# A change to a kernel

A Trainium2 kernel in raw Bass. Each change is traced through the code before it is run; then its result is given, and at the end why.

## The kernel

This version passes the check below. Parts that the changes do not touch are left out, as marked.

~~~python
from contextlib import ExitStack
import numpy as np
import concourse.bass as bass
from concourse import mybir
F32 = mybir.dt.float32
BF16 = mybir.dt.bfloat16
ALU = mybir.AluOpType
ACT = mybir.ActivationFunctionType
AX = mybir.AxisListType
P = 128
B, T, D = 8, 128, 128
BT = B * T
# ... lines 13 to 20 left out
NK = NM * 16
# ... lines 22 to 25 left out
NS = 16
XH = 8
# ... lines 28 to 32 left out
PACKS = {
    "first": [("w_qkvgb", 3 * D + 2 * H), ("gate_bias", 2), ("xT", BT), ("ident", P)],
    "early": [("w_out0", D), ("wq0", D), ("wk0", D), ("wv0", D), ("wo0", D), ("bq0", 1), ("bk0", 1),
              ("bv0", 1), ("mask_k", NK), ("mask_v", D), ("ctxT", B * TC)],
    "fold": [("wq1T", XH * D), ("wk1T", XH * D), ("wv1T", XH * D), ("wo1", XH * D), ("bq1", XH), ("bv1", XH)],
    "late": [("w1", FF), ("b1", NF), ("theta", NF), ("w_re", NF), ("w_im", NF), ("w2", NF * D), ("w_in", 2 * DI),
             ("b_in", 2 * NH), ("w_x", NH * 2 * NS), ("w_dt", NH * DI), ("b_dt", NH), ("w_out", NH * D),
             ("a_log", NH * NS), ("d_skip", NH), ("b_x", 1), ("g_lat", 1), ("be_lat", 1), ("g_med", 1), ("be_med", 1),
             ("w_r", D), ("w_k", D), ("w_v", D), ("mu_r", 1), ("mu_k", 1),
             ("pick", 2 * NS)],
# ... lines 43 to 65 left out
def decoder(nc, first, x, early, context, fold, late, rows, out):
    with ExitStack() as ctx:
        sems = {}
        def S(name):
            name = RIDES[name][0] if name in RIDES else name
            if name not in sems:
                sems[name] = ctx.enter_context(nc.semaphore(name))
            return sems[name]
# ... lines 74 to 83 left out
        def W(name):
            pack, at, w = where[name]
            return tiles[pack][:, at:at + w]
        row_in = sb("rows_in", [P, len(ROWS), D])
        pick = sb("pick_wide", [3 * 2 * NS, NS, P], BF16)
# ... lines 89 to 92 left out
        key0 = sb("key0", [P, B, NK])
# ... lines 94 to 97 left out
        fold_qk = sb("fold_qk", [P, XH, D])
        fold_vo = sb("fold_vo", [P, XH, D])
        fold_bq = sb("fold_bq", [P, XH])
# ... lines 101 to 115 left out
        neg_a = sb("neg_a", [P, NH, NS])
# ... lines 117 to 145 left out
        def bank(k, n=1):
            return ps[:, k * BANK:(k + n) * BANK]
# ... lines 148 to 205 left out
        s3_banks = (0, 4, 6, 2)
        s3_th, s3_n, s3_sin, s3_cf, s3_bias = (sb(f"s3_{name}", [P, n * NF])[:] for name, n in
                                               (("th", 2), ("n", 2), ("sin", 2), ("cf", 1), ("bias", 1)))
        A = Arena()
        u4 = A(NH * BT).rearrange("p (n t) -> p n t", n=NH)
        gz = A(NH * BT).rearrange("p (n t) -> p n t", n=NH)
        dt = A(NH * BT).rearrange("p (n t) -> p n t", n=NH)
        dtu = A(NH * BT).rearrange("p (n t) -> p n t", n=NH)
        bc_parts = A(BT // 2).bitcast(BF16)
        diag_d = A(NH * P).rearrange("p (n c) -> p n c", n=NH)
        late_q = A.at
        bc_f = A(BT)
        bc_r = A(BT)
        HW = BT // 2
        NFADE, NBUF = 6, 4
        fade = A(NFADE * HW).rearrange("p (n t) -> p n t", n=NFADE)
        hist_at = A.at
        hist = A(NBUF * HW).rearrange("p (n t) -> p n t", n=NBUF)
        seen = A(NBUF * HW).rearrange("p (n t) -> p n t", n=NBUF)
        c_wide = A(NBUF * HW).rearrange("p (n t) -> p n t", n=NBUF)
        dt_e = A(NH * BT).rearrange("p (n t) -> p n t", n=NH)
        dt_l = A(3 * HW).rearrange("p (n t) -> p n t", n=3)
        yg = dt_e
        s3_ang = arena[:, hist_at:hist_at + NF * BT].rearrange("p (n t) -> p n t", n=NF)
        s3_t = c_wide.rearrange("p n t -> p (n t)").rearrange("p (n t) -> p n t", n=2)
# ... lines 231 to 237 stand in the diff
        def at_step(q):
            return q // NK4, q % NK4 // NS, q % NS
        def chain(q):
            return bank(1 + q % 3)
        def y_bank(m):
            return bank(5 if m % 2 else 0)
        def y_back(m):
            return bank((0, 5, 0, 7)[m])
        def c_ready(q):
            return S(f"c_wide{q % NBUF}"), 16 * (q // NBUF + 1)
        NU = 4 * B
        CTX_BANKS = (4, 6)
        QUERY_STEPS = [NK4 + k for k in (9, 10, 11, 13, 14, 16, 17, 19)]
        folded = [tiles["fold"][:, k * HW:(k + 1) * HW] for k in range(4)]
        lower = [arena[:, late_q + k * HW:late_q + (k + 1) * HW] for k in range(4)]
        s5_q = [folded + lower,
# ... lines 254 to 260 stand in the diff
        omm = A(2)
        xpad = arena[:, 0:B * (T + 1)].rearrange("p (b t) -> p b t", b=B)
        kact = arena[:, BT + B:2 * BT + B]
        gate6 = arena[:, 2 * BT + B:3 * BT + B]
# ... lines 265 to 270 stand in the diff
            return bank(6) if u < EARLY else bank(2 + u % 2)
# ... lines 272 to 278 stand in the diff
            return bank(7 if g == 0 and h >= 4 else 6 + h % 2)
        def within_chunk(tt, c):
            return tt(prod_a[:, 0:C, c % NR].rearrange("p j t i -> p t i j"), att[:, c].unsqueeze(2).to_broadcast([P, C, DH, C]),
                      U[:, c].unsqueeze(1).to_broadcast([P, C, DH, C]), ALU.mult)
        def substitute(tt, then, room, first_chunk, end, i):
            n, left, cs = end - first_chunk, C - 1 - i, slice(first_chunk, end)
            terms = room[:, 0:n * left * 2 * DH].rearrange("p (c t n) -> p c t n", c=n, t=left)
            then(tt(terms, low[:, cs, i + 1:, i:i + 1].to_broadcast([P, n, left, 2 * DH]),
                    X[:, cs, i:i + 1, :].to_broadcast([P, n, left, 2 * DH]), ALU.mult))
            return tt(X[:, cs, i + 1:, :], X[:, cs, i + 1:, :], terms, ALU.subtract)
        def substitute_ps(tt, then, i):
            n, left = NC - NP, C - 1 - i
            terms = sub_t[:, 0:n * left * 2 * DH].rearrange("p (c t n) -> p c t n", c=n, t=left)
            then(tt(terms, low[:, own, i + 1:, i:i + 1].to_broadcast([P, n, left, 2 * DH]),
                    X_ps[:, own, i:i + 1].to_broadcast([P, n, left, 2 * DH]), ALU.mult))
            return tt(X_ps[:, own, i + 1:], X_ps[:, own, i + 1:], terms, ALU.subtract)
        block = ctx.enter_context(nc.Block())
        @block.sync
        def _(sp):
            soon = 3 * D + 2 * H + 2 + BT // 2
            sp.dma_start(tiles["first"][:, 0:soon], first[:, 0:soon]).then_inc(S("first_in"), 16)
            sp.dma_start(tiles["first"][:, soon:], first[:, soon:]).then_inc(S("second_in"), 16)
            sp.dma_start(kv_ctx[0:TC], context).then_inc(S("ctx_in"), 16)
            sp.dma_start(tiles["fold"][:], fold).then_inc(S("fold_in"), 16)
            sp.dma_start(tiles["early"][:], early).then_inc(S("early_in"), 16)
# ... lines 304 to 306 left out
            for g in range(2):
                sp.wait_ge(S("xdbl"), g + 1)
                sp.dma_start(c_rows[:, cols(g)], bc_f[NS:2 * NS, cols(g)]).then_inc(S(f"c_stored{g}"), 16)
                for q in range(g * NK4, (g + 1) * NK4):
# ... lines 311 to 313 left out
                    sp.dma_start(c_wide[:, q % NBUF], c_rows[q % NS, cols(g)].partition_broadcast(P)).then_inc(S(f"c_wide{q % NBUF}"), 16)
# ... lines 315 to 319 left out
        def _(ve):
# ... lines 321 to 447 left out
            for c in range(NC):
# ... lines 449 to 453 left out
                if c:
                    wc = w_ps[:, c] if c < NC - NP else w_lent[:, c - (NC - NP)]
                    for g, h in enumerate(rows_i):
# ... lines 457 to 460 left out
                    for g, h in enumerate(rows_i):
                        half_join(g)
                        nc.vector.tensor_reduce(U[:, c, h], ut[:, h], AX.X, ALU.add).then_inc(S("u_ready"), 1)
                if c + 1 < NC:
                    for g, h in enumerate(rows_i):
# ... lines 466 to 470 left out
                    for g, h in enumerate(rows_i):
# ... lines 472 to 485 left out
            def key_rows(n):
                ve.wait_ge(S("key0_mm"), n + 1)
                stt(key0[:, n * HB:(n + 1) * HB],
                    bank(n)[:, 0:HB * TC].rearrange("p (b t) -> p b t", b=HB)[:, :, 0:NK], W("bk0"),
                    W("mask_k").unsqueeze(1).to_broadcast([P, HB, NK]), ALU.add, ALU.mult).then_inc(S("key0"), 1)
# ... lines 491 to 602 left out
            def drive_of(q):
                g, n, s = at_step(q)
                ve.wait_ge(S("b_mm"), q + 1)
                if s == 0 and q:
                    ve.wait_ge(S("dtu_ready"), q // NS)
# ... lines 608 to 634 left out
                nc.vector.tensor_reduce(s5_max[:, u % 2], sim, AX.X, ALU.max, negate=True).then_inc(S("sim_max"), 1)
            def inverse5(u):
                ve.wait_ge(S("exp5"), 2 * (u + 1))
                return nc.vector.reciprocal(s5_rden[:, u % 2], s5_den[:, u % 2])
            def normal5(u):
                then(inverse5(u))
                pr = s5_p[:, u % 2]
                tt(pr, pr, s5_rden[:, u % 2].unsqueeze(2).to_broadcast([P, 2, KV]), ALU.mult).then_inc(S("prob5"), 1)
            drive_of(0)
            for q in range(NQ):
                if q + 1 < NQ:
                    drive_of(q + 1)
                scan_of(q)
                if q == 0:
                    landed(3, 1, 7)
                if q == 18:
                    b_left(1).then_inc(S("bc_left"), 1)
                if q == 21:
                    ve.wait_ge(*after("bc_mid", 1))
                    b_low(1)
                if q == 31:
                    gate_turned(0)
                if q == NK4 + 3:
                    gate_turned(1)
                if q == NK4 + 5:
# ... lines 660 to 666 stand in the diff
                        shift(u)
            last = NQ - 1
            ve.wait_ge(S("scan"), NQ)
            ve.wait_ge(*c_ready(last))
            ve.wait_ge(S("seen_used"), last - NBUF + 1)
            tt(seen[:, last % NBUF], hist[:, last % NBUF], c_wide[:, last % NBUF], ALU.mult).then_inc(S("read_last"), 1)
            def add5(b):
                ve.wait_ge(S("y5_part"), 4 * (b + 1))
                if b % HB == 0:
                    ve.wait_ge(S("residual"), 7 + b // HB)
                tt(xrow[:, 1, b], out5_bank(b), xres[:, b], ALU.add).then_inc(S("y5_out"), 1)
            def stat5(b):
                ve.wait_ge(S("y5_out"), b + 1)
                then(nc.vector.bn_stats(stats[:, b], xrow[:, 1, b]))
                then(nc.vector.bn_aggr(mv[:, b], stats[:, b]))
                for first, last in PARTS:
                    if b == last - 1:
                        ts(veps[:, first:last], mv[:, first:last, 1], EPS, None, ALU.add).then_inc(S("var"), 1)
            def finish5(part):
                norm_finish(5, part, range(*PARTS[part]), sbuf_rows(1), xrow[:, 1])
            def gated_residual(part):
                first, last = PARTS[part]
                h = slice(first * T, last * T)
                ve.wait_ge(S("recept"), part + 1)
                ve.wait_ge(S("kv_mm"), last)
                then(stt(gate6[:, h], gate6[:, h], 1.0, bank(key6[part])[:, 0:(last - first) * T], ALU.add, ALU.mult))
                then(stt(xrow[:, 0, first:last], gate6[:, h].rearrange("p (b c) -> p b c", c=D), 0.5,
                         xrow[:, 1, first:last], ALU.mult, ALU.add))
            def variances6(part):
                first, last = PARTS[part]
                statistics(range(first, last), sbuf_rows(0))
                ts(veps[:, first:last], mv[:, first:last, 1], EPS, None, ALU.add).then_inc(S("var"), 1)
            def finish6(part):
                norm_finish(6, part, range(*PARTS[part]), sbuf_rows(0), xrow[:, 0])
            shift(EARLY + 1)
            for k in range(EARLY, NU):
                normal5(k)
                if k + 2 < NU:
# ... lines 705 to 717 stand in the diff
                    stat5(k // 4 - 1)
                if k == 20:
                    finish5(0)
                if k == 27:
                    gated_residual(0)
                if k == 28:
                    variances6(0)
                if k == 29:
                    finish6(0)
            finish5(1)
            add5(B - 1)
            stat5(B - 1)
            finish5(2)
            gated_residual(1)
            variances6(1)
            gated_residual(2)
            variances6(2)
            finish6(1)
            finish6(2)
        @block.gpsimd
        def _(po):
            count = [0]
            def step(ins):
                count[0] += 1
                ins.then_inc(S("pool_step"), 1)
            def join():
                po.wait_ge(S("pool_step"), count[0])
            def then(ins):
                step(ins)
# ... lines 747 to 913 left out
            for q in range(NQ - 1):
# ... lines 915 to 928 left out
                if q == NK4 + 9:
                    po.wait_ge(S("fold_bo_sum"), 1)
                    tt(fold_bo[:], fold_bo[:], row_in[:, ROWS.index("bo1")], ALU.add).then_inc(S("fold_bo"), 1)
                if q == NK4 + 5:
# ... lines 933 to 938 left out
                if q == NK4 + 13:
                    scaled_latents(0, 0)
                if q == NK4 + 16:
                    scaled_latents(0, 1)
                if q == NK4 + 22:
                    po.wait_ge(S("fold_bo"), 1)
                    residual_half(5, 0, fold_bo[:])
                if q == NK4 + 25:
# ... lines 947 to 955 left out
            for n, (w, mu) in enumerate((("w_k", "mu_k"), ("w_r", "mu_r"))):
# ... lines 957 to 965 left out
        def _(ac):
# ... lines 967 to 973 left out
            def columns_out(n, g):
                ac.wait_ge(S("turned"), (n - 1) * B + HB * (g + 1))
                act(xcol[:, g * HB:(g + 1) * HB], turned_bank(n, g).rearrange("p (b t) -> p b t", b=HB),
                    ACT.Copy).then_inc(S("xcol"), 1)
            def squared(b):
                act(sq[:, :, b], qkvt[:, 0:2 * DH, b], ACT.Square).then_inc(S("square"), 1)
            for b in range(0, B, 2):
                ac.wait_ge(S("qkv_mm"), b + 1)
                act(qkvt[:, :, b], bank(b)[:, 0:3 * D + 2 * H].rearrange("p (n h) -> p n h", h=H), ACT.Copy).then_inc(S("qkv_even"), 1)
# ... lines 983 to 993 left out
            for n, dst in enumerate((gates[:, 0:T], gates[:, T:])):
# ... lines 995 to 1002 left out
            act(k_ps, K, ACT.Copy).then_inc(S("k_ps"), 1)
            ac.wait_ge(S("w_start"), 1)
            ac.wait_ge(S("beta_v"), 1)
            act(w_ps[:, own], X[:, own, :, DH:], ACT.Copy).then_inc(S("w_ps"), 1)
            ac.wait_ge(S("late_in"), 16)
            act(pick[:], W("pick")[0:96, 0:NS].unsqueeze(2).to_broadcast([96, NS, P]), ACT.Copy).then_inc(S("pick"), 1)
            for g in range(2):
                ac.wait_ge(S("fold_qk_mm"), 4 * (g + 1))
                act(fold_qk[:, 4 * g:4 * g + 4], bank(6 + g).rearrange("p (h c) -> p h c", h=4), ACT.Copy).then_inc(S("fold_qk"), 1)
# ... lines 1012 to 1017 left out
            act(kend_ps, Kend.rearrange("p c t j -> p c j t"), ACT.Copy).then_inc(S("kend_ps"), 1)
            def raw_scores(t):
                k, n = (6, NC * t * (t + 1) // 2) if t < C - 1 else (7, 0)
                ac.wait_ge(S("att_mm"), 1 if t < C - 1 else 2)
                act(att[:, :, t, 0:t + 1], bank(k)[:, n:n + NC * (t + 1)].rearrange("p (c i) -> p c i", i=t + 1),
                    ACT.Copy).then_inc(S("att_raw"), 1)
            ac.wait_ge(S("cleared"), 4)
            ac.wait_ge(S("solved"), 1)
            act(U[:, 0], v_ps[:, 0].rearrange("p t i -> p i t"), ACT.Copy).then_inc(S("u_first"), 1)
            act(X[:, 1:NC - NP, :, 0:DH], v_ps[:, 1:NC - NP], ACT.Copy).then_inc(S("u_first"), 1)
            def outputs_out(g):
                n = (NR - g * NTAIL) * C
                ac.wait_ge(S("o_mm"), NR * (g + 1) - g * NTAIL)
                act(osb.rearrange("p (i t) -> p i t", i=DH)[:, :, g * NR * C:g * NR * C + n],
                    bank(6 + g)[:, 0:n * DH].rearrange("p (t i) -> p i t", i=DH), ACT.Copy).then_inc(S("osb"), 1)
            for c in range(NC - 1):
# ... lines 1034 to 1037 left out
                if c == NC - NP - 1:
                    ac.wait_ge(S("solved_last"), 1)
                    act(w_lent, X[:, lent, :, DH:], ACT.Copy).then_inc(S("w_ps"), 1)
                if c:
                    if c >= 3:
                        ac.wait_ge(S("u_ready"), 2 * (c - 2))
                    act(u_terms[:, c % 2, :, :, DH], X[:, c, :, 0:DH].rearrange("p t i -> p i t"), ACT.Copy).then_inc(S("u0_laid"), 1)
# ... lines 1045 to 1047 left out
                act(s_terms[:, c % 2, :, :, C], state[:, c], ACT.Copy, scale=gcum[:, c, C - 1:C]).then_inc(S("s_laid"), 1)
# ... lines 1049 to 1051 left out
            act(u_terms[:, (NC - 1) % 2, :, :, DH], X[:, NC - 1, :, 0:DH].rearrange("p t i -> p i t"), ACT.Copy).then_inc(S("u0_laid"), 1)
            table_of(ACT.Exp)
            outputs_out(1)
            for i, k in ((4, 7), (6, 5)):
                ac.wait_ge(S("o_rows_mm"), i + 2)
                act(ot.rearrange("p (n i) -> p n i", i=DH)[:, :, i:i + 2],
                    bank(k)[:, 0:2 * P].rearrange("p (i n) -> p n i", i=2), ACT.Copy).then_inc(S("o_rows_second"), 1)
            for g in range(2):
                ac.wait_ge(S("o_cols_mm"), 4 * g + 4)
                act(otT[:, 512 * g + 256:512 * (g + 1)], o_cols_bank(2 * g + 1), ACT.Copy).then_inc(S("o_cols_second"), 1)
# ... lines 1062 to 1069 left out
            def turned0(g):
                ac.wait_ge(S("probT0_mm"), HB * (g + 1))
                act(s2_pT[0:NK, g * 512:(g + 1) * 512], bank(4 + g)[0:NK], ACT.Copy).then_inc(S("probT0"), 1)
# ... lines 1073 to 1085 left out
            act(na, na, ACT.Copy, scale=-1.0).then_inc(S("neg_a"), 1)
# ... lines 1087 to 1124 left out
            for m in range(2):
                ac.wait_ge(S("turned"), 2 * B + 2 * (m + 1))
                act(xcol[:, 2 * m:2 * m + 2], bank(4 - 3 * m)[:, 0:2 * T].rearrange("p (b t) -> p b t", b=2),
                    ACT.Copy).then_inc(S("xcol"), 1)
# ... lines 1129 to 1153 left out
            def fading(q):
                g, n, s = at_step(q)
                if s == 0:
                    ac.wait_ge(S("dt"), q // NS + 1)
# ... lines 1158 to 1172 left out
            table_of(ACT.Exp)
            ac.wait_ge(S("fade_zero"), 1)
            ac.wait_ge(S("neg_a"), 2)
            fading(0)
            fading(1)
            fading(2)
            def latents_out(g):
                ac.wait_ge(S("turned"), 3 * B + HB * (g + 1))
                act(kvT[:, g * HB:(g + 1) * HB, TC:], bank(6 + g).rearrange("p (b t) -> p b t", b=HB), ACT.Identity,
                    bias=W("be_lat"), scale=W("g_lat")).then_inc(S("kvT_lat"), 1)
            def query_out(g, h):
                ac.wait_ge(S("q5_mm"), g * XH + h + 1)
                act(s5_q[g][h], query_bank(g, h), ACT.Identity,
                    bias=fold_bq[:, h:h + 1], scale=float(D) ** -0.5).then_inc(S("q5"), 1)
            def exponentials(u):
                ac.wait_ge(S("sim_max"), u + 1)
                if u >= 2:
                    ac.wait_ge(S("probT5_mm"), u - 1)
                for h in range(2):
                    act(s5_p[:, u % 2, h], sim_bank(u)[:, h * 256:h * 256 + KV], ACT.Exp, bias=s5_max[:, u % 2, h:h + 1],
                        accum_out=s5_den[:, u % 2, h:h + 1]).then_inc(S("exp5"), 1)
            def turned_out(u):
                ac.wait_ge(S("probT5_mm"), u + 1)
                if u >= 2:
                    ac.wait_ge(S("z5_mm"), u - 1)
# ... lines 1198 to 1206 stand in the diff
            def scaled5(u):
                ac.wait_ge(*after("inverse5", u + 1))
                for h in range(2):
                    ins = act(s5_p[:, u % 2, h], s5_p[:, u % 2, h], ACT.Copy, scale=s5_rden[:, u % 2, h:h + 1])
                ins.then_inc(S("prob5"), 1)
            def ahead(q):
                return min(2 * q + 3, q + 5) if q < 25 else max(29, q + 3)
            faded = 3
            for q in range(NQ):
                if q == 0:
                    step_abs(1, 6, block_of(dt_e, 1))
                    step_relu(1, 6, block_of(dt, 1))
                if q == 1:
                    step_exp(1, block_of(dt_e, 1))
                if q == 3:
                    for k in range(2):
                        ac.wait_ge(S("fold_vo_mm"), 4 * (k + 1))
                        act(fold_vo[:, 4 * k:4 * k + 4], bank(4 + k).rearrange("p (h c) -> p h c", h=4), ACT.Copy).then_inc(S("fold_vo"), 1)
                if q == 2:
                    ac.wait_ge(*after("mean_rstd3", 1))
                    for b in range(HB):
                        act(xrow[:, 1, HB + b], bank(7)[:, b * D:(b + 1) * D], ACT.Identity, bias=mean_rstd[:, HB + b:HB + b + 1],
                            scale=rstd[:, HB + b:HB + b + 1]).then_inc(S("normed"), 1)
                if q == 5:
                    columns_out(3, 1)
# ... lines 1232 to 1243 left out
                if q == 19:
                    ac.wait_ge(S("bc_left"), 2)
                    act(bc_parts[32:64, cols(1)], bc_r[32:64, cols(1)], ACT.Copy).then_inc(S("bc_mid"), 1)
# ... lines 1247 to 1251 left out
                if q % NS == 2 and q > NS:
                    y_out(q // NS - 1)
# ... lines 1254 to 1261 left out
                if q in (29, 30):
                    k = q - 29
                    ac.wait_ge(S("ctxT5_mm"), HB * (k + 1))
                    act(kvT[:, k * HB:(k + 1) * HB, 0:TC], bank(CTX_BANKS[k]).rearrange("p (b t) -> p b t", b=HB)[:, :, 0:TC],
                        ACT.Identity, bias=W("be_med"), scale=W("g_med")).then_inc(S("kvT_ctx"), 1)
                if q in (32, 33):
                    k = q - 32
                    ac.wait_ge(*after("ctx_back", HB * (k + 1)))
                    act(kv_ctx[0:TC, k * HB:(k + 1) * HB], bank(CTX_BANKS[k])[0:TC].rearrange("p (b c) -> p b c", b=HB),
                        ACT.Copy).then_inc(S("kv_ctx"), 1)
                if q == NK4 + 3:
                    ac.wait_ge(S("fold_bo_mm"), 1)
                    act(fold_bq[:], bank(7)[:, 0:XH], ACT.Copy, scale=float(D) ** -0.5).then_inc(S("fold_bq"), 1)
                    act(fold_bo[:], bank(7)[:, D:2 * D], ACT.Copy).then_inc(S("fold_bo_sum"), 1)
                if q == NK4 + 6:
                    ac.wait_ge(S("lat_rstd"), 1)
                    for b in range(HB):
                        act(kv_lat[:, b], bank(4)[:, b * D:(b + 1) * D], ACT.Identity, bias=lat_mean[:, b:b + 1],
                            scale=lat_rstd[:, b:b + 1]).then_inc(S("normed"), 1)
                if q == NK4 + 8:
                    latents_out(0)
                    ac.wait_ge(*after("mean_rstd", 1))
                    for b in range(HB):
                        act(xrow[:, 0, b], bank(4)[:, b * D:(b + 1) * D], ACT.Identity, bias=mean_rstd[:, b:b + 1],
                            scale=rstd[:, b:b + 1]).then_inc(S("normed"), 1)
# ... lines 1287 to 1294 stand in the diff
                        exponentials(u)
                    if q == NK4 + q_turn:
                        turned_out(u)
                    if q == NK4 + q_mix:
                        mixed_out(u)
                while faded <= min(ahead(q), NQ - 1):
                    fading(faded)
                    faded += 1
            def columns6_out(part):
                first, last = PARTS[part]
                ac.wait_ge(S("turned"), 4 * B + last)
                act(xpad[:, first:last, 1:], bank(turned6[part])[:, 0:(last - first) * T].rearrange("p (b t) -> p b t", t=T),
                    ACT.Copy).then_inc(S("xpad"), 1)
            def square6(part):
                first, last = PARTS[part]
                kg = kact[:, first * T:last * T]
                ac.wait_ge(S("k6_mm"), part + 1)
                act(kg, bank(key6[part])[:, 0:(last - first) * T], ACT.Relu).then_inc(S("k_relu"), 1)
                ac.wait_ge(S("k_relu"), part + 1)
                act(kg, kg, ACT.Square).then_inc(S("k_act"), 1)
            def tanh6(part):
                first, last = PARTS[part]
                ac.wait_ge(S("r6_mm"), last)
                act(gate6[:, first * T:last * T], bank(turned6[part])[:, 0:(last - first) * T], ACT.Tanh,
# ... lines 1319 to 1325 stand in the diff
                if k + 1 < NU:
                    exponentials(k + 1)
# ... lines 1328 to 1336 stand in the diff
                    square6(0)
                if k == 25:
                    tanh6(0)
            square6(1)
            columns6_out(2)
            tanh6(1)
            square6(2)
            tanh6(2)
        @block.tensor
        def _(pe):
            mm, turn = nc.tensor.matmul, nc.tensor.transpose
            xT = W("xT").rearrange("p (b t) -> p b t", b=B)
            def stay_awake(n, k):
                for _ in range(n):
                    mm(bank(k)[:, 0:256], ident, W("w_qkvgb")[:, 0:256], start=True, stop=True)
            def turn_half(n, g):
                for b in range(g * HB, (g + 1) * HB):
                    pe.wait_ge(S("normed"), normed(n, b + 1))
                    turn(turned_bank(n, g)[:, b % HB * T:(b % HB + 1) * T], xrow[:, n % 2, b], ident).then_inc(S("turned"), 1)
            pe.wait_ge(S("first_in"), 16)
            for b in range(B):
                if b == HB:
                    pe.wait_ge(S("second_in"), 16)
                mm(bank(b)[:, 0:3 * D + 2 * H], xT[:, b], W("w_qkvgb"), start=True, stop=True).then_inc(S("qkv_mm"), 1)
            pe.wait_ge(S("qkv_even"), B // 2)
# ... lines 1362 to 1367 left out
            for n in range(2):
                if n:
                    pe.wait_ge(S("gates"), 2)
                for j in range(DH):
                    ins = mm(norm2[n], sq[:, (1 - n) * DH + j].rearrange("p b h -> p (b h)"), ident, is_transpose=True,
# ... lines 1373 to 1381 left out
            fq, fk = (W(n).rearrange("p (h c) -> p h c", h=XH) for n in ("wq1T", "wk1T"))
            fv, fo = (W(n).rearrange("p (h c) -> p h c", h=XH) for n in ("wv1T", "wo1"))
            for h in range(XH):
                mm(bank(6, 2)[:, h * D:(h + 1) * D], fq[:, h], fk[:, h], start=True, stop=True).then_inc(S("fold_qk_mm"), 1)
# ... lines 1386 to 1389 left out
            for k, (at, end) in enumerate(((0, cells), (cells, cells + NC * C))):
                pe.wait_ge(S("gram_q"), C - 1 + k)
                for j in range(DH):
                    ins = mm(bank(6 + k)[:, 0:end - at], ident, gram_j[:, at:end, j], start=(j == 0), stop=(j == DH - 1))
                ins.then_inc(S("att_mm"), 1)
            def residual_in(n, g, k):
# ... lines 1396 to 1399 left out
                mm(bank(k), ident, xres[:, g * HB:(g + 1) * HB], start=True, stop=False)
            pe.wait_ge(S("att_raw"), C)
            pe.wait_ge(*after("u_first", 2))
            for c in range(0, NC - NTAIL, 4):
# ... lines 1404 to 1411 left out
                for n, (pr, terms) in enumerate(((prod_s, DH), (prod_a, C))):
                    pe.wait_ge(S("prods"), 2 * (c + n_c - 1) + n + 1)
                    for j in range(terms):
                        ins = mm(bank(6 + c // NR)[:, at:at + n_c * C * DH], ident,
# ... lines 1416 to 1422 left out
            def key0_of(g):
                mm(bank(g)[:, 0:HB * TC], W("wk0"), W("ctxT")[:, g * HB * TC:(g + 1) * HB * TC],
# ... lines 1425 to 1434 left out
            def project1(g):
                for b in range(g * HB, (g + 1) * HB):
                    if b % 2 == 0:
                        pe.wait_ge(S("o_cols_second" if b % HB else "o_cols"), g + 1)
                    mm(bank(2, 2)[:, b * D:(b + 1) * D], otT[:, b * T:(b + 1) * T], W("w_out0"),
# ... lines 1440 to 1446 left out
            for g in range(2):
                for b in range(g * HB, (g + 1) * HB):
                    ins = mm(bank(6, 2)[0:NK, b * D:(b + 1) * D], cT[:, b, 0:NK], W("wv0"), start=True, stop=True)
                ins.then_inc(S("val0_mm"), 1)
            def query0(g):
                pe.wait_ge(S("xcol"), g + 1)
                mm(bank(g), W("wq0"), xcol[:, g * HB:(g + 1) * HB], start=True, stop=True).then_inc(S("q0_mm"), 1)
            def scores0(g):
                pe.wait_ge(S("q0"), g + 1)
                for b in range(g * HB, (g + 1) * HB):
                    mm(bank(2, 2)[:, b * T:b * T + NK], s2_q[:, b * T:(b + 1) * T], key0[:, b],
# ... lines 1458 to 1462 left out
            def mix0(g):
                pe.wait_ge(S("probT0"), g + 1)
                pe.wait_ge(S("val0"), g + 1)
                for b in range(g * HB, (g + 1) * HB):
                    mm(bank(0, 2)[:, b * T:(b + 1) * T], val0[0:NK, b], s2_pT[0:NK, b * T:(b + 1) * T],
                       start=True, stop=True).then_inc(S("o0_mm"), 1)
            def project2(g):
                pe.wait_ge(S("o0"), g + 1)
                for b in range(g * HB, (g + 1) * HB):
                    mm(bank(2, 2)[:, b * D:(b + 1) * D], s2_oT[:, b * T:(b + 1) * T], W("wo0"),
                       start=False, stop=b % HB == HB - 1).then_inc(S("projected"), 1)
            turn_half(1, 0)
            pe.wait_ge(S("key0"), 1)
            stay_awake(2, 0)
            query0(0)
            pe.wait_ge(S("key0"), 2)
# ... lines 1479 to 1497 left out
            def hidden(k, blocks=(0, 1)):
                g = k // 2
                pe.wait_ge(S("xcol"), 2 + g + 1)
                for m in blocks:
                    f = 2 * (k % 2) + m
                    mm(bank(s3_banks[k] + m), W("w1")[:, f * P:(f + 1) * P], xcol[:, g * HB:(g + 1) * HB],
                       start=True, stop=True).then_inc(S("hid_mm"), 1)
            def project3(g, k):
                for first in (0, 2):
                    pe.wait_ge(*((S("act3"), first + 2) if g == 0 else after("act3_second", first + 2)))
                    for b in range(g * HB, (g + 1) * HB):
                        for f in (first, first + 1):
                            ins = mm(bank(k)[:, b % HB * D:(b % HB + 1) * D], s3_act[g][:, f, b % HB * T:(b % HB + 1) * T], w2[:, f],
# ... lines 1511 to 1524 left out
            def project4(n, g, k, sem):
                mm(bank(k), W("w_in")[:, n * P:(n + 1) * P], xcol[:, g * HB:(g + 1) * HB],
# ... lines 1527 to 1530 left out
            for m in range(2):
                pe.wait_ge(S("xcol"), 5 + m)
                for n in range(NH):
                    ins = mm(bank(4 + n)[:, 2 * m * T:2 * (m + 1) * T], W("w_in")[:, n * P:(n + 1) * P], xcol[:, 2 * m:2 * m + 2],
# ... lines 1535 to 1539 left out
            def narrow(g, k, n):
                return mm(bank(k)[0:32], wx[:, n], u4[:, n, cols(g)], start=(n == 0), stop=(n == NH - 1))
            def steps(m, k, n):
                return mm(bank(k), wdt[:, n, m % 2 * P:(m % 2 + 1) * P], u4[:, n, cols(m // 2)], start=(n == 0), stop=(n == NH - 1))
# ... lines 1544 to 1554 left out
            def widen_b(q):
# ... lines 1556 to 1560 left out
                if q == NK4:
                    pe.wait_ge(S("bc_parts"), 2)
                mm(chain(q), pick[:, s], bc_parts[0:96, cols(g)], start=True, stop=True).then_inc(S("b_mm"), 1)
            def skip_term(n, g):
                for b in range(HB):
                    mm(y_bank(n)[:, b * T:(b + 1) * T], u4[:, n, (g * HB + b) * T:(g * HB + b + 1) * T], diag_d[:, n],
                       start=(b == 0), stop=False)
            def accumulate(p):
# ... lines 1569 to 1572 left out
                last = p % NS == NS - 1
                for b in range(HB):
                    ins = mm(y_bank(p // NS)[:, b * T:(b + 1) * T], seen[:, p % NBUF, b * T:(b + 1) * T], ident,
# ... lines 1576 to 1585 left out
            def output4(g, k, batches, landed=False):
                pe.wait_ge(S("y_gated"), NH * (g + 1))
                for b in batches:
                    for n in range(NH):
                        ins = mm(bank(k)[:, b * D:(b + 1) * D], yg[:, n, (g * HB + b) * T:(g * HB + b + 1) * T], wo[:, n],
# ... lines 1591 to 1597 left out
            def query(g, h):
                pe.wait_ge(S("kvT_lat"), g + 1)
                if g == 0 and h >= 4:
                    pe.wait_ge(S("q5"), h)
                elif h >= 2:
                    pe.wait_ge(S("q5"), g * XH + h - 1)
                mm(query_bank(g, h), fold_qk[:, h], kvT[:, g * HB:(g + 1) * HB, TC:], start=True, stop=True).then_inc(S("q5_mm"), 1)
            def similar(u):
# ... lines 1606 to 1610 left out
                pe.wait_ge(S("q5"), b // HB * XH + h + 2)
                for i in range(2):
                    ins = mm(sim_bank(u)[:, i * 256:i * 256 + KV], s5_q[b // HB][h + i][:, b % HB * T:(b % HB + 1) * T], kvT[:, b],
                             start=True, stop=True)
                ins.then_inc(S("sim"), 1)
            def turn_probabilities(u):
                pe.wait_ge(S("prob5"), u + 1)
                if u == 0:
                    pe.wait_ge(S("q5"), 3)
                elif u < EARLY:
                    pe.wait_ge(S("probT5"), u)
                elif u >= EARLY + 2:
                    pe.wait_ge(S("probT5"), u - 1)
                for h in range(2):
                    turn(turned5_bank(u)[0:TC, h * T:(h + 1) * T], s5_p[:, u % 2, h, 0:TC], ident)
                    ins = turn(turned5_bank(u)[:, (2 + h) * T:(3 + h) * T], s5_p[:, u % 2, h, TC:], ident)
                ins.then_inc(S("probT5_mm"), 1)
            def mix_context(u):
                b = u // 4
                if 0 < u < NU - 1:
                    pe.wait_ge(S("z5"), u)
                if u % (4 * HB) == 0:
                    pe.wait_ge(S("q5"), XH)
                    pe.wait_ge(S("kv_lat"), b // HB + 1)
                pe.wait_ge(S("probT5"), u + 1)
                mm(mixed5_bank(u), kv_ctx[0:TC, b], s5_pT[0:TC, u % 2, 0:2 * T], start=True, stop=False)
                mm(mixed5_bank(u), kv_lat[:, b], s5_pT[:, u % 2, 2 * T:], start=False, stop=True).then_inc(S("z5_mm"), 1)
            def output5(u):
                b, h = u // 4, 2 * (u % 4)
                pe.wait_ge(S("z5"), u + 1)
                if u == 0:
                    pe.wait_ge(S("y0_out"), 4)
                    pe.wait_ge(S("fold_vo"), 2)
# ... lines 1644 to 1650 stand in the diff
                first, last = PARTS[part]
                for b in range(first, last):
                    pe.wait_ge(S("normed"), normed(5, b + 1))
                    turn(bank(turned6[part])[:, (b - first) * T:(b - first + 1) * T], xrow[:, 1, b], ident).then_inc(S("turned"), 1)
            def keys6(part):
                first, last = PARTS[part]
                pe.wait_ge(*after("w_mixed", 4))
                pe.wait_ge(S("xpad"), part + 2)
                k6 = bank(key6[part])[:, 0:(last - first) * T]
                mm(k6, w_now[:, 0], xpad[:, first:last, 1:], start=True, stop=False)
                mm(k6, w_prev[:, 0], xpad[:, first:last, 0:T], start=False, stop=True).then_inc(S("k6_mm"), 1)
            def gates6(part, batches):
                first = PARTS[part][0]
                for b in batches:
                    r6 = bank(turned6[part])[:, (b - first) * D:(b - first + 1) * D]
                    mm(r6, xpad[:, b, 1:], w_now[:, 1], start=True, stop=False)
                    mm(r6, xpad[:, b, 0:T], w_prev[:, 1], start=False, stop=True).then_inc(S("r6_mm"), 1)
            def out6(part):
                first, last = PARTS[part]
                pe.wait_ge(S("k_act"), part + 1)
                for b in range(first, last):
                    mm(bank(key6[part])[:, (b - first) * D:(b - first + 1) * D], kact[:, b * T:(b + 1) * T], W("w_v"),
                       start=True, stop=True).then_inc(S("kv_mm"), 1)
            pe.wait_ge(S("bc_parts"), 1)
            pe.wait_ge(S("pick"), 1)
# ... lines 1676 to 1683 left out
            for q in range(NQ):
                if q + 2 < NQ:
                    widen_b(q + 2)
                if q >= 2:
                    p = q - 2
                    if p % NS == 0:
                        skip_term(p // NS % NH, p // NK4)
                    accumulate(p)
                if q in (1, 2):
                    for h in range(4 * (q - 1), 4 * q):
                        mm(bank(4, 2)[:, h * D:(h + 1) * D], fold_v[:, h], fold_o[:, h], start=True, stop=True).then_inc(S("fold_vo_mm"), 1)
# ... lines 1695 to 1699 left out
                if q == 6:
                    pe.wait_ge(S("xcol"), 7)
                    pe.wait_ge(S("fold_vo"), 2)
# ... lines 1703 to 1742 left out
                    for i in range(HB):
                        turn(bank(CTX_BANKS[k])[0:TC, i * D:(i + 1) * D], kvT[:, k * HB + i, 0:TC],
                             ident).then_inc(S("ctx_back"), 1)
                if NK4 - 1 <= q < NK4 + 3:
                    for h in range(2 * (q - NK4 + 1), 2 * (q - NK4 + 2)):
                        mm(bank(7)[:, h:h + 1], fk[:, h], W("bq1")[:, h:h + 1], start=(h == 0), stop=False)
                        last = mm(bank(7)[:, D:2 * D], W("bv1")[:, h:h + 1].to_broadcast([P, P]), fo[:, h],
                                  start=False, stop=(h == XH - 1))
                    if h == XH - 1:
                        last.then_inc(S("fold_bo_mm"), 1)
                if q == 30:
                    turn_back(0)
                if q == NK4 + 2:
                    turn_back(1)
                if q == NK4 + 4:
                    pe.wait_ge(S("kv_ctx"), 2)
                    residual_in(4, 0, 4)
                    output4(0, 4, range(HB), landed=True)
                if NK4 + 5 <= q < NK4 + 7:
                    stay_awake(2, 6)
                if q == NK4 + 7:
                    turn_latents(0)
                if q + 1 in QUERY_STEPS:
                    query(0, QUERY_STEPS.index(q + 1))
                if q == NK4 + 19:
# ... lines 1768 to 1775 stand in the diff
                        mix_context(u)
                    if q == NK4 + q_sim:
                        similar(u)
            accumulate(NQ - 2)
            accumulate(NQ - 1)
            pe.wait_ge(S("scan"), NQ)
            mixed = 0
            for k in range(EARLY, NU + 3):
# ... lines 1784 to 1794 stand in the diff
                if k < NU:
# ... lines 1796 to 1809 stand in the diff
                    keys6(0)
                    gates6(0, range(HB))
                if k == 25:
                    out6(0)
                if k == NU + 1:
                    turn6(1)
            keys6(1)
            gates6(1, range(HB, B - 2))
            turn6(2)
            gates6(1, range(B - 2, B - 1))
            out6(1)
            keys6(2)
            gates6(2, range(B - 1, B))
            out6(2)
_INS = ["first", "x", "early", "context", "fold", "late", "rows"]
def layout(i):
    i = {k: np.asarray(v) for k, v in i.items()}
    def col(v):
        return v.reshape(-1, P).T
    def blocks(w):
        return w.reshape(-1, P, w.shape[-1]).transpose(1, 0, 2).reshape(P, -1)
    def tall(w):
        out = np.zeros((P,) + w.shape[1:], w.dtype)
        out[:w.shape[0]] = w
        return out
    def heads_t(w):
        return w.reshape(D, XH, D).transpose(2, 1, 0).reshape(D, -1)
    ch, tok = np.arange(P), np.arange(P)
    mask = (ch[:, None] // DH == tok[None, :] % H).astype(np.float32)
    v = {
        "xT": i["x"].transpose(2, 0, 1).reshape(P, BT),
# ... lines 1841 to 1849 left out
        "wk1T": heads_t(i["L1_xattn_Wkv"][:, :XH * D]), "wv1T": heads_t(i["L1_xattn_Wkv"][:, XH * D:]),
        "wo1": blocks(i["L1_xattn_Wo"]), "bq1": col(i["L1_xattn_bq"]), "bv1": col(i["L1_xattn_bkv"][XH * D:]),
# ... lines 1852 to 1862 left out
        "pick": tall(np.tile(np.eye(2 * NS, dtype=np.float32), (3, 1))),
# ... lines 1864 to 1884 left out
~~~

## The check

Each version is built for the chip and then run in the instruction-level simulator with its race detector on. The run must end, and the outputs must be finite and agree with the reference within bounds. A version can fail by a data race, a semaphore race, a deadlock, NaN or inf, wrong values, a read of memory that it has not written, or a refusal by the build. The simulator fills memory that was never written with NaN and refuses most reads of bytes that still belong to an earlier tile.

## Change 1, to the kernel above

~~~diff
--- before.py
+++ after.py
@@ -231,7 +231,7 @@
         s3_act = [tile.rearrange("p n t -> p (n t)").rearrange("p (f t) -> p f t", f=NF) for tile in (dt_e, gz)]
         NK4 = NH * NS
         NQ = 2 * NK4
-        EARLY = 6
+        EARLY = 7
         c_rows = nc.dram_tensor("c_rows_dram", (NS, BT), F32).ap()
         def cols(g):
             return slice(g * HW, (g + 1) * HW)
@@ -254,7 +254,9 @@
                 [arena[:, 2 * NH * BT + k * HW:2 * NH * BT + (k + 1) * HW] for k in range(XH)]]
         s5_p = A(2 * 2 * KV).rearrange("p (n h k) -> p n h k", n=2, h=2)
         s5_pT = A(2 * 512).rearrange("p (n i) -> p n i", n=2)
-        s5_z = W("xT").rearrange("p (n i) -> p n i", n=4)
+        NZ = 6
+        z_rooms = ([W("xT")[:, k * 256:(k + 1) * 256] for k in range(4)]
+                   + [key0.rearrange("p b n -> p (b n)")[:, k * 256:(k + 1) * 256] for k in range(NZ - 4)])
         s5_max = A(4).rearrange("p (n h) -> p n h", n=2)
         s5_den = A(4).rearrange("p (n h) -> p n h", n=2)
         s5_rden = A(4).rearrange("p (n h) -> p n h", n=2)
@@ -265,6 +267,8 @@
         w_now = tiles["early"][:, 0:2 * D].rearrange("p (n c) -> p n c", n=2)
         w_prev = tiles["early"][:, 2 * D:4 * D].rearrange("p (n c) -> p n c", n=2)
         turned6, key6 = (6, 4, 2), (7, 0, 3)
+        def z_room(u):
+            return z_rooms[u % NZ]
         def sim_bank(u):
             return bank(4 if u < 4 or u % 2 else 0)
         def turned5_bank(u):
@@ -272,7 +276,7 @@
         def mixed5_bank(u):
             if u == NU - 1:
                 return bank(0)[:, 0:2 * T]
-            return bank(7 if u < 4 else 1)[:, 0:2 * T]
+            return bank(7 if u < EARLY - 2 else 1)[:, 0:2 * T]
         def out5_bank(b):
             return bank(5)[:, (b % 4) * D:(b % 4 + 1) * D]
         def query_bank(g, h):
@@ -660,7 +664,7 @@
                     landed(4, 0, 4)
                 if q == NK4 + 20:
                     gate_turned(2)
-                for u, (q_max, q_sum) in enumerate(((12, 14), (16, 18), (19, 21), (22, 24), (25, 27), (27, 29), (29, NS * 2))):
+                for u, (q_max, q_sum) in enumerate(((12, 14), (16, 18), (19, 21), (22, 24), (24, 26), (26, 28), (28, 30), (30, NK4))):
                     if q == NK4 + q_sum:
                         inverse5(u).then_inc(S("inverse5"), 1)
                     if q == NK4 + q_max:
@@ -705,13 +709,13 @@
                     shift(k + 2)
                 if k == EARLY:
                     gate_turned(3)
-                if k == 7:
+                if k == 8:
                     add_residual(4, 1, bank(6))
-                if k == 8:
+                if k == 9:
                     variances(1)
-                if k == 9:
+                if k == 10:
                     latents(1)
-                if k == 10:
+                if k == 11:
                     normal4(1)
                 if k >= 6 and k % 4 == 2:
                     add5(k // 4 - 1)
@@ -1198,9 +1202,9 @@
                 act(s5_pT[:, u % 2], turned5_bank(u), ACT.Copy).then_inc(S("probT5"), 1)
             def mixed_out(u):
                 ac.wait_ge(S("z5_mm"), u + 1)
-                if u >= 4:
-                    ac.wait_ge(S("y5_part"), u - 3)
-                act(s5_z[:, u % 4], mixed5_bank(u), ACT.Copy).then_inc(S("z5"), 1)
+                if u >= NZ:
+                    ac.wait_ge(S("y5_part"), u - NZ + 1)
+                act(z_room(u), mixed5_bank(u), ACT.Copy).then_inc(S("z5"), 1)
             def y_out(m):
                 ac.wait_ge(S("seen_used"), (m + 1) * NS)
                 act(yg[:, m % 2, cols(m // 2)], y_bank(m), ACT.Copy).then_inc(S("y0_out"), 1)
@@ -1287,8 +1291,8 @@
                 if q in QUERY_STEPS:
                     query_out(0, QUERY_STEPS.index(q))
                 for u, (q_exp, q_scale, q_turn, q_mix) in enumerate(((13, 15, 16, 22), (17, 19, 20, 24), (20, 22, 23, 26),
-                                                                     (23, 25, 26, 29), (26, 28, 29, 32), (28, 30, 32, 32),
-                                                                     (30, 32, 32, 32))):
+                                                                     (23, 25, 26, 29), (25, 27, 28, 31), (27, 29, 30, 32),
+                                                                     (29, 31, 32, 32), (31, 32, 32, 32))):
                     if q == NK4 + q_scale:
                         scaled5(u)
                     if q == NK4 + q_exp:
@@ -1319,7 +1323,7 @@
                     scale=0.5).then_inc(S("recept"), 1)
             y_out(3)
             for k in range(EARLY, NU + 2):
-                if k == 11:
+                if k == 12:
                     latents_out(1)
                 if k <= NU:
                     turned_out(k - 1)
@@ -1328,9 +1332,9 @@
                 mixed_out(k - 2)
                 if k == NU + 1:
                     columns6_out(1)
-                if 12 <= k < 12 + XH // 2:
-                    query_out(1, 2 * (k - 12))
-                    query_out(1, 2 * (k - 12) + 1)
+                if 13 <= k < 13 + XH // 2:
+                    query_out(1, 2 * (k - 13))
+                    query_out(1, 2 * (k - 13) + 1)
                 if k == 22:
                     columns6_out(0)
                 if k == 24:
@@ -1644,7 +1648,7 @@
                 if h == 0 and b:
                     pe.wait_ge(S("y5_out"), b)
                 for i in range(2):
-                    ins = mm(out5_bank(b), s5_z[:, u % 4, i * T:(i + 1) * T], fold_vo[:, h + i],
+                    ins = mm(out5_bank(b), z_room(u)[:, i * T:(i + 1) * T], fold_vo[:, h + i],
                              start=(h + i == 0), stop=(h + i == XH - 1))
                 ins.then_inc(S("y5_part"), 1)
             def turn6(part):
@@ -1768,8 +1772,8 @@
                     turn_back(2)
                 if q == NK4 + 22:
                     pe.wait_ge(S("y_gated"), NH + 1)
-                for u, (q_sim, q_turn, q_mix) in enumerate(((11, 15, 21), (15, 19, 23), (18, 22, 25), (21, 25, 28), (24, 28, 32),
-                                                            (26, 30, 32), (28, 32, 32), (30, 32, 32))):
+                for u, (q_sim, q_turn, q_mix) in enumerate(((11, 15, 21), (15, 19, 23), (18, 22, 25), (21, 25, 28), (23, 27, 30),
+                                                            (25, 29, 32), (27, 31, 32), (29, 32, 32), (31, 32, 32))):
                     if q == NK4 + q_turn:
                         turn_probabilities(u)
                     if q == NK4 + q_mix:
@@ -1784,11 +1788,11 @@
                 if k + 2 < NU:
                     similar(k + 2)
                 if k == EARLY:
-                    pe.wait_ge(S("z5"), 4)
+                    pe.wait_ge(S("z5"), EARLY - 2)
                     turn_back(3)
                 if k >= NU and k < NU + 2:
                     mix_context(k - 2)
-                if k >= 6:
+                if k >= EARLY:
                     while mixed <= k - 3:
                         output5(mixed)
                         mixed += 1
@@ -1796,14 +1800,14 @@
                     mix_context(k - 2)
                 if k < NU:
                     turn_probabilities(k)
-                if k == 7:
+                if k == 8:
                     pe.wait_ge(S("probT5"), EARLY)
                     output4(1, 6, range(HB))
-                if k == 10:
+                if k == 11:
                     turn_latents(1)
-                if 11 <= k < 11 + XH // 2:
-                    query(1, 2 * (k - 11))
-                    query(1, 2 * (k - 11) + 1)
+                if 12 <= k < 12 + XH // 2:
+                    query(1, 2 * (k - 12))
+                    query(1, 2 * (k - 12) + 1)
                 if k == 21:
                     turn6(0)
                 if k == 23:
~~~

### Trace

1. The diff, hunk by hunk.
- `EARLY` goes 6 to 7. It moves `turned5_bank` (bank 6 for u < 7) and every `range(EARLY, ...)` loop.
- `s5_z` (4 rooms in xT) becomes `z_rooms`: 4 rooms in xT plus 2 in `key0`, with `NZ = 6` and `z_room(u)`.
- `mixed5_bank`: bank 7 for u < 5, was u < 4.
- VectorE q table: 8 entries, was 7.
- VectorE k steps: 7, 8, 9, 10 become 8, 9, 10, 11. `if k >= 6 and k % 4 == 2` stays.
- ScalarE: `mixed_out` waits and room, q table of 8, `latents_out(1)` at 12, `query_out` from 13.
- TensorE: `output5` room, q table of 9, `z5` wait of `EARLY - 2`, `if k >= EARLY`, and `output4`, `turn_latents` and `query` one trip later.

2. Rooms. xT has BT = 1024 columns, so four rooms of 256 fit. Two rooms in `key0` need 8*NK >= 512, so NK >= 64; NK = NM*16 and NM is left out. The printed readers of `key0` are the `scores0` matmuls, long before u = 4. `mixed_out(6)` reuses room 0 and waits `y5_part` >= 1, which is `output5(0)` done. For u = 9 it waits 4, which is `output5(3)`. The reuse distance matches the count.

3. Do the q tables hand over to the k loops? With NS = 16 and the old `NS * 2` standing where `NK4` now stands, NK4 = 32, so an entry of 32 never fires. VectorE does `shift` 0..7 and `inverse5` 0..6, then `shift(EARLY + 1)` = 8, `normal5(7)` and `shift(9)`. ScalarE does exponentials 0..7, scaled 0..6, turned 0..5 and mixed 0..4, then at k = 7 `turned_out(6)`, `exponentials(8)` and `mixed_out(5)`. TensorE does sim 0..8, turn 0..6 and mix 0..4, then at k = 7 `similar(9)`, `mix_context(5)` and `turn_probabilities(7)`. Nothing is skipped or doubled here.

4. Could the tighter q steps block one another? Take u = 6: sim on TensorE at 27, `shift` at 28, exponentials at 29, `inverse5` at 30, `scaled5` at 31, turn at 31. Turn 6 waits `probT5` >= 6, given by `turned_out(5)` at ScalarE 30, which needs turn 5 at TensorE 29, which needs `scaled5(5)` at 29 after `inverse5(5)` at 28. Each wait points to an earlier or equal step with no loop. The waits inside `shift` and `similar` are partly left out.

5. PSUM banks. Bank 7 holds mixed 0..4; `turn_back(3)` uses bank 7 (`y_back(3)`) after `z5` >= 5, which is `mixed_out(4)`. Turn 6 uses bank 6, and `output4(1, 6, ...)` at k = 8 waits `probT5` >= 7, which is `turned_out(6)`. Mixed 5 uses bank 1 and turn 7 bank 3, both after `pe.wait_ge(S("scan"), NQ)`. `similar(4)` in bank 0 at step 23 follows the `y_gated` wait at 22. These close.

6. Queries of group 1. TensorE issues 0 and 1 at k = 12 and ScalarE copies them at k = 13. `similar(16)` at TensorE k = 14 waits `q5` >= 8 + 0 + 2 = 10, reached at ScalarE k = 13. `similar(17)` at k = 15 waits 12, reached at ScalarE k = 14, whose `mixed_out(12)` needs the mix of TensorE k = 14. `similar(19)` at k = 17 waits 16, reached at k = 16. The delay is tolerated.

7. TensorE's `if k >= EARLY` with `while mixed <= k - 3`. Before, k = 6 issued `output5` 0..3. Now k = 7 is first and issues 0..4 in one go. `output5(4)` has b = 1, h = 0 and executes `if h == 0 and b: pe.wait_ge(S("y5_out"), b)`, a wait for `y5_out` >= 1. Who supplies that 1?

8. `y5_out` is incremented by `add5(b)`: `tt(xrow[:, 1, b], ...).then_inc(S("y5_out"), 1)`. The calls are `add5(k // 4 - 1)` under `if k >= 6 and k % 4 == 2` and the final `add5(B - 1)`. In the old loop k = 6, 10, ..., 30 gave b = 0..6, and the last call b = 7. The loop is `for k in range(EARLY, NU)`, now starting at 7. The k values with k % 4 == 2 are 10, 14, 18, 22, 26, 30, giving b = 1..6. `add5(0)` and its `stat5(0)` are never issued. Could a left-out line call it? `add5` is defined after the q loop, and VectorE's code from there to its end is printed, here or in the diff; no other call exists.

9. Follow the values. At k = 7 TensorE finishes `output5` 0..3, so `y5_part` = 4, and stops at `output5(4)` with `y5_out` = 0. That is before `mix_context(5)` and `turn_probabilities(7)`. VectorE at k = 7 can do `normal5(7)`, `shift(9)` (from `similar(9)`, issued at the top of k = 7) and `gate_turned(3)` (`turn_back(3)` precedes the outputs). At k = 8 `shift(10)` needs `similar(10)`, which TensorE issues at k = 8. VectorE stops there. Its first `add5` stands at k = 10 and waits `y5_part` >= 8 besides, while TensorE stays at 4. ScalarE stops at `turned_out(7)`, wanting `probT5_mm` >= 8.

10. Even apart from TensorE, `add5(1)` would give `y5_out` = 1 while `stat5(1)` straight after waits `y5_out` >= 2 on the same queue. The count is one short for good, whatever the timing.

11. Ranking. The lost `add5(0)` is certain on every schedule: TensorE waits for `y5_out` >= 1 and VectorE waits for TensorE. The missing statistics of batch 0 would spoil values, but the run never gets that far. The size of `key0` rests on the unseen NM and gives no finding. The forecast is a deadlock just after the q loop, at k = 7 on TensorE and k = 8 on VectorE.

Verdict before the run: it deadlocks (chance of passing: 3 in 100).

### Result

The version deadlocked.

~~~text
DeadlockException: Deadlock detected!
simulate(): machine quiescent with 27 timeline(s) still parked — deadlock:
  core 0 I-1586: parked on SemWait { wait: SyncWait { sync_type: semaphore, id: 184, ant_name: Some("sim"), wait_mode: sem_ge_imm, wait_value: Some(11), wait_reg: None }, receive_overhead_ns: 7 }
  core 0 I-2451: parked on SemWait { wait: SyncWait { sync_type: semaphore, id: 154, ant_name: Some("var"), wait_mode: sem_ge_imm, wait_value: Some(12), wait_reg: None }, receive_overhead_ns: 35 }
  core 0 I-253: parked on SemWait { wait: SyncWait { sync_type: semaphore, id: 116, ant_name: Some("normed"), wait_mode: sem_ge_imm, wait_value: Some(48), wait_reg: None }, receive_overhead_ns: 0 }
[cut]
~~~

## Trying a fix

Steps 8 and 9 found this fault. The first entry, `sim` >= 11, is `shift(10)` in VectorE's k = 8 trip. `var` >= 12 and `normed` >= 48 have likely waiters in left-out lines; the rest is cut. `add5(0)` and `stat5(0)` must return at k = `EARLY`.

~~~diff
--- before.py
+++ after.py
@@ -718,5 +718,5 @@
                 if k == 11:
                     normal4(1)
-                if k >= 6 and k % 4 == 2:
+                if k == EARLY or k % 4 == 2:
                     add5(k // 4 - 1)
                     stat5(k // 4 - 1)
~~~

At k = 7, `7 // 4 - 1` is 0, so batch 0 gets its sum and statistics; k = 10 to 30 still give 1 to 6. TensorE issues `similar(9)`, `turn_back(3)` and `output5(0)` to `output5(3)` before it needs `y5_out` >= 1, so VectorE can reach `add5(0)`. The risk is a second fault in left-out helpers, since `normal4(1)` now follows `stat5(1)`. They likely touch different batches, so a pass is favoured. Chance of passing: 86 in 100.

The patched version passed the check.

The run confirms the one-line patch in the simulator; the patched version was not run on a chip. It cures the fault: batch 0 gets its sum and statistics, and every part of the change stays. Against the first kernel one trip of distance is lost, through the later loop start and not through the patch: TensorE reaches `output5(4)` at k = 7 and holds `mix_context(5)` until VectorE's `add5(0)` of the same trip. The remarks on left-out waiters and helpers were guesses. The line of `shift` that waits on `sim` is left out too, so naming `shift(10)` as the first entry rests on the count: `similar(10)` gives the eleventh `sim`.

## Why change 1 failed

The rule comes from the code: a `wait_ge` needs its increments, and here they come from a call that a residue test selects. Before the change the loop began at k = 6, which passes `k % 4 == 2`. That trip held both `output5` 0 to 3 on TensorE and `add5(0)` on VectorE, one trip ahead of `output5(4)`.

A chip would hang too; the hang-debugging page of the Trainium skill lists unsatisfiable semaphore waits as a usual cause.

The trace in hindsight. The trace's forecast of a deadlock was right, and steps 7 and 8 decided it. Step 9's VectorE stop at `shift(10)` agrees with the message.

Step 9 is false where it says "ScalarE stops at `turned_out(7)`". In trip k = 7 ScalarE meets `mixed_out(5)` first, which waits for `z5_mm` >= 6. Only mixes 0..4 were issued, so the count is 5, and step 9 itself has TensorE stopped before `mix_context(5)`. The cause is unaffected.

Step 2 left the size of `key0` open, and step 4 the left-out waits in `shift` and `similar`. The patched version keeps the rooms and the step tables and passes, which settles both for the simulator.

To carry over. When a constant that starts a software-pipelined loop is moved, list for each `k`-keyed call inside it which indices the old and new ranges issue, and count the increments against every wait. A residue test such as `k % 4 == 2` can silently lose its first hit.
